# A change to a kernel

A Trainium2 kernel in raw Bass. Each change is traced through the code before it is run; then its result is given, and at the end why.

## The inputs

From the reference program:

~~~python
kernel_name = 'mk_conv_seq_d2_conv_nhwc256_r2_46553b'
~~~

The reference program's inputs, by name, type and shape:

~~~text
x: float32 [32, 56, 56, 128]
L0_conv_w1: float32 [1, 1, 128, 64]
L0_conv_g1: float32 [64]
L0_conv_b1: float32 [64]
L0_conv_m1: float32 [64]
L0_conv_v1: float32 [64]
L0_conv_w2: float32 [3, 3, 2, 64]
L0_conv_g2: float32 [64]
L0_conv_b2: float32 [64]
L0_conv_m2: float32 [64]
L0_conv_v2: float32 [64]
L0_conv_w3: float32 [1, 1, 64, 128]
L0_conv_g3: float32 [128]
L0_conv_b3: float32 [128]
L0_conv_m3: float32 [128]
L0_conv_v3: float32 [128]
L1_conv_norm1_w: float32 [128]
L1_conv_norm1_b: float32 [128]
L1_conv_qkv_w: float32 [384, 128]
L1_conv_proj_w: float32 [128, 128]
L1_conv_proj_b: float32 [128]
L1_conv_cpb_w1: float32 [256, 2]
L1_conv_cpb_b1: float32 [256]
L1_conv_cpb_w2: float32 [8, 256]
L1_conv_h_times: float32 []
L1_conv_pow_para: float32 []
L1_conv_ws_scalar: float32 []
L1_conv_ws_scalar2: float32 []
L1_conv_norm2_w: float32 [128]
L1_conv_norm2_b: float32 [128]
L1_conv_fc1_w: float32 [512, 128]
L1_conv_fc1_b: float32 [512]
L1_conv_fc2_w: float32 [128, 512]
L1_conv_fc2_b: float32 [128]
~~~

## The kernel

This version passes the check below. Parts that the changes do not touch are left out, as marked.

~~~python
import numpy as np
from collections import namedtuple
from contextlib import ExitStack
import concourse.bass as bass
from concourse import mybir
B, H, W, C = 32, 56, 56, 128
MID = 64
TAPS = 9
HEADS, D = 8, 16
WIN, SHIFT = 7, 3
N = WIN * WIN
STRIPS = H // WIN
WINS = W // WIN
PAIRS = WINS // 2
PT = 2 * N
ST = WINS * N
NS = B * STRIPS
QUADS = 4
QROWS = 64
HID = 4 * C
HC = HID // 128
REL = (2 * WIN - 1) ** 2
# ... lines 23 to 25 left out
ROWS = 8
CHUNKS = H // ROWS
CT = 2 * W
TILES = ROWS * W // CT
CHT = ROWS * W
HP = W + 2
BPAIRS = B // 2
LEAD = 5
MOVES = PAIRS + 1
# ... lines 35 to 40 left out
    img = np.zeros((H, W))
# ... lines 42 to 54 left out
    row = np.arange(PT) // N
# ... lines 56 to 63 left out
        self.fixed = isinstance(k, int)
        self.n = c if self.fixed else 2 * k + c
        self.u = c % 2
        self.half = c // 2 if self.fixed else k + c // 2
    def back(self, d):
        return Strip(self.k, self.c - d)
    def there(self):
        return not self.fixed or 0 <= self.c < NS
def wait(e, sem, value):
    if not isinstance(value, int) or value > 0:
        e.wait_ge(sem, value)
# ... lines 75 to 82 left out
def over_chunks(e, step, bias_steps):
    for c in range(CHUNKS + 2):
        step(0, c)
        bias_steps(c)
# ... lines 87 to 97 stand in the diff
    fp32r = mybir.dt.float32r
    ALU = mybir.AluOpType
    ACT = mybir.ActivationFunctionType
    AX = mybir.AxisListType
    ctx = ExitStack()
    with ctx:
        def sb(name, shape, dtype=fp32):
            return ctx.enter_context(nc.sbuf_tensor(name, shape, dtype))
# ... lines 106 to 111 stand in the diff
        vmask = sb("vmask_sb", [PT, HEADS, D])
# ... lines 113 to 121 stand in the diff
        b3 = sb("b3", [128, 4, C])
        b3_var, b3_rstd, b3_scale, b3_shift, b3_bias = [sb(f"b3_{i}", [128, C]) for i in range(5)]
        wqkv = sb("wqkv", [C, 3 * C])
# ... lines 125 to 136 stand in the diff
        par = sb("par", [2, 4])
# ... lines 138 to 140 left out
        t_prod, t_mag, t_sign, t_scaled, t_exp, t_pow, t_signed, tab = [sb(f"tab{i}", [2, REL]) for i in range(8)]
# ... lines 142 to 144 left out
        biasm = sb("biasm", [128, 2, QUADS, PAIRS, 2, N])
# ... lines 146 to 180 stand in the diff
        xct_ps = [sem(f"xct_ps{m}") for m in range(2)]
# ... lines 182 to 208 stand in the diff
        @block_.sync
        def _(sp):
            def conv_load_in(dst, src):
                CONV_LOADS.append(dst)
                sp.dma_start(dst, src).then_inc(conv_load, 16)
            def load(dst, src):
                LOADS.append(dst)
                sp.dma_start(dst, src).then_inc(wload, 16)
# ... lines 217 to 242 left out
                conv_load_in(w2raw[:, t, :], bass.AP(tensor=a["w2"].tensor, offset=t * 2 * MID,
                                                     ap=[[0, MID], [MID, 2], [1, MID]]))
# ... lines 245 to 249 left out
            load(vmask[:], a["vmask"].rearrange("p (h d) -> p h d", h=HEADS))
# ... lines 251 to 258 stand in the diff
            load(projb[:], everywhere("proj_b", PT))
# ... lines 260 to 302 left out
            def block(dram, img, r, c, nj):
                d = dram[img, bass.ds(r, WIN), c:c + nj, :]
                return d.rearrange("i j c -> j i c")
            def load_strip(img, s, u):
                n = STRIPS * img + s
                wait(sp, xn_sb, n - 1)
                wait(sp, res1_sb, n - 1)
                for p in range(PAIRS):
# ... lines 311 to 327 stand in the diff
                for s in range(STRIPS):
                    if s + LEAD < STRIPS:
# ... lines 330 to 344 stand in the diff
                    for i in range(CPB // 128):
                        mm = nc.tensor.matmul(bank[6][:, REL * i:REL * i + REL], cpbw1[:, 128 * i:128 * i + 128],
                                              tab[:], start=True, stop=True)
                    mm.then_inc(prep, 1)
# ... lines 349 to 365 left out
            def conv1(gp, c):
                n = CHUNKS * gp + c
                wait(pe, h1_sb, n)
                for m in range(2):
                    pe.wait_ge(xct_sb[m], n + 1)
                    mm = nc.tensor.matmul(bank[2][MID * m:MID * m + MID, 0:CHT], w1[:], xct[:, m, :],
                                          start=True, stop=True)
                mm.then_inc(conv1_ps, 1)
            def conv2(gp, c):
# ... lines 375 to 387 stand in the diff
                pe.wait_ge(h2_sb, n + 1)
                wait(pe, xc_summed, 2 * n)
                for m in range(2):
                    for t in range(TILES):
                        mm = nc.tensor.matmul(bank[4 + m][0:CT, C * t:C * t + C],
                                              h2[MID * m:MID * m + MID, c % 2, CT * t:CT * t + CT],
                                              w3[MID * m:MID * m + MID, :], start=True, stop=True)
                    mm.then_inc(conv3_ps[m], 1)
            def convs(gp, c):
# ... lines 397 to 403 left out
                    conv3(gp, c - 2)
# ... lines 405 to 410 stand in the diff
                for p in range(PAIRS):
                    mm = nc.tensor.transpose(ring[:, PT * p:PT * p + PT], src[:, p, :], ident[0:PT, 0:PT])
                mm.then_inc(full, 1)
            def values(t, j):
                wait(pe, b_out[j], b_before(t, 0))
# ... lines 416 to 424 left out
            def scores(t, r, i):
                pe.wait_ge(a_out, A_JOBS * t.n + 3)
                wait(pe, s_out, QUADS * (t.n - 1) + 2 * r + 2)
                for w in range(4 * i, 4 * i + 4):
                    p, v = divmod(w, 2)
                    for q in (2 * r, 2 * r + 1):
                        mm = nc.tensor.matmul(bank[q][QROWS * v:QROWS * v + QROWS, 2 * N * p:2 * N * p + 2 * N],
# ... lines 432 to 434 left out
                if i == 1:
# ... lines 436 to 489 stand in the diff
                if t3.there():
# ... lines 491 to 505 left out
                if t3.there():
                    hidden(t3, 3)
# ... lines 508 to 534 stand in the diff
            def step(name, *args, **kw):
                at(act, name)
                nc.scalar.activation(*args, **kw).then_inc(prep, 1)
# ... lines 538 to 556 left out
            act.wait_ge(prep, len(CONV_PREP))
            def xct_out(gp, c):
                n = CHUNKS * gp + c
                act.wait_ge(xct_ps[0], n + 1)
                wait(act, conv1_ps, n)
                nc.scalar.activation(xct[:, 0, :], bank[0][:, 0:CHT], ACT.Copy).then_inc(xct_sb[0], 1)
            def h1_out(gp, c):
                n = CHUNKS * gp + c
# ... lines 565 to 571 stand in the diff
                n = CHUNKS * gp + c
                act.wait_ge(conv2_ps, n + 1)
                wait(act, conv3_ps[1], n if c == 0 else CHUNKS * gp + max(c - 1, 0))
                nc.scalar.activation(h2[:, c % 2, :], bank[3][:, 0:CHT], ACT.Relu,
                                     scale=bn_scale[:, 1:2], bias=bn_bias[:, 1:2]).then_inc(h2_sb, 1)
# ... lines 577 to 599 left out
            def q_out(t):
                act.wait_ge(a_full, A_JOBS * t.n + 2)
                wait(act, s_full, 2 * t.n)
                nc.scalar.activation(qt[:, :, 0:N], RA[:, 0:ST].rearrange("c (w n) -> c w n", n=N),
                                     ACT.Copy).then_inc(a_out, 1)
            def k_out(t):
                act.wait_ge(a_full, A_JOBS * t.n + 3)
                for hh in range(2):
                    i = nc.scalar.activation(km[:, :, hh, :], RA[:, 0:ST].rearrange("c (w n) -> c w n", n=N),
                                             ACT.Identity, scale=headmask[:, hh:hh + 1])
# ... lines 610 to 640 stand in the diff
                    gelu(t3, 1)
# ... lines 642 to 647 left out
                if t1.there():
# ... lines 649 to 665 stand in the diff
            def step(name, f, *args, **kw):
# ... lines 667 to 683 stand in the diff
                    step("softplus", V.tensor_tensor, out=par_sp[:, 0:3], in0=par_pos[:, 0:3], in1=par_ln[:, 0:3],
# ... lines 685 to 688 left out
                    step("product", V.tensor_scalar, t_prod[:], coords[:], par_sp[:, 0:1], None, ALU.mult)
                if c == 4:
                    step("scaled", V.tensor_scalar, t_scaled[:], t_mag[:], par_sp[:, 1:2], 1e-6, ALU.mult, ALU.add)
                    step("exponent", V.tensor_copy, t_exp[:], sig[:].to_broadcast([2, REL]))
                if c == 5:
# ... lines 694 to 704 stand in the diff
                dve.wait_ge(xct_ps[1], n + 1)
                wait(dve, conv1_ps, n)
# ... lines 707 to 715 stand in the diff
                for m in range(2):
                    dve.wait_ge(conv3_ps[m], n + 1)
                    x_m = xc[:, c, m].rearrange("p t c -> p (t c)")
                    V.tensor_tensor(out=x_m, in0=bank[4 + m][0:CT, :], in1=x_m, op=ALU.add).then_inc(xc_summed, 1)
# ... lines 720 to 729 left out
            dve.wait_ge(tb_load, 16 * PT)
# ... lines 731 to 734 left out
            i.then_inc(biasm_done, 1)
# ... lines 736 to 748 stand in the diff
                        b = biasm[:, int(t.n % STRIPS == STRIPS - 1), q]
                    else:
                        b = biasm[:, bass.ds((t.half % (STRIPS // 2)) // (STRIPS // 2 - 1), 1), q]
# ... lines 752 to 801 stand in the diff
            def strips(t):
# ... lines 803 to 822 stand in the diff
                    x2_out(t1)
            over_strips(dve, strips)
        @block_.gpsimd
        def _(pool):
            P = nc.gpsimd
            def step(name, f, *args, **kw):
                at(pool, name)
                f(*args, **kw).then_inc(prep, 1)
            def tt(o, x, y_, op):
                return P.tensor_tensor(out=o, in0=x, in1=y_, op=op)
            step("half", P.memset, half[:], -0.5)
# ... lines 834 to 839 stand in the diff
                    ("b3", b3, b3_shift, b3_rstd, b3_scale, b3_bias, b3_var)):
# ... lines 841 to 846 left out
            def convs(gp, c):
                if c < CHUNKS:
# ... lines 849 to 851 left out
                    P.tensor_tensor(out=x_c, in0=x_c, in1=b3_bias[0:CT].unsqueeze(1).to_broadcast(
                        [CT, 2 * TILES, C]), op=ALU.add).then_inc(xc_biased, 1)
            def bias_steps(c):
                if c == 4:
                    step("power", tt, t_pow[:], t_scaled[:], t_exp[:], ALU.pow)
# ... lines 857 to 891 stand in the diff
                for r in range(2):
                    pool.wait_ge(max_done, 2 * t.n + r + 1)
                    s_r = sc[:, t.u, 2 * r:2 * r + 2].rearrange("p q k h m -> p (q k h) m")
# ... lines 895 to 906 stand in the diff
                    subtract(t)
                if ahead.there():
                    residual1(ahead)
            over_strips(pool, strips)
# ... lines 911 to 937 left out
~~~

## The check

Each version is built for the chip and then run in the instruction-level simulator with its race detector on. The run must end, and the outputs must be finite and agree with the reference within bounds. A version can fail by a data race, a semaphore race, a deadlock, NaN or inf, wrong values, a read of memory that it has not written, or a refusal by the build. The simulator fills memory that was never written with NaN and refuses most reads of bytes that still belong to an earlier tile.

## Change 1, to the kernel above

~~~diff
--- before.py
+++ after.py
@@ -87,11 +87,12 @@
     with e.Fori(1, BPAIRS) as gp:
         for c in range(CHUNKS + 2):
             step(gp, c)
-CONV_PREP = ["border", "half", "quarter", "relb_clear", "qt_clear",
+CONV_PREP = ["border", "half", "quarter", "relb_clear", "qt_clear", "st_clear",
              "bn_var", "bn_rstd", "bn_scale", "bn_shift", "bn_bias",
              "b3_var", "b3_rstd", "b3_scale", "b3_shift", "b3_bias", "w3", "w2", "w2_hi", "w2_lo"]
 BIAS_PREP = ["abs", "exp", "ln", "positive", "softplus", "denominator", "sigmoid", "recip", "product", "magnitude",
-             "sign", "scaled", "exponent", "power", "signed", "tab", "hidden_ps", "hidden", "table_ps", "table", "ones"]
+             "sign", "scaled", "exponent", "power", "signed", "tab", "hidden_ps", "hidden", "table_ps", "table",
+             "fc1_hi", "fc1_lo", "fc2_hi", "fc2_lo"]
 PREP = CONV_PREP + BIAS_PREP
 def program(nc, a, out):
     fp32 = mybir.dt.float32
@@ -106,6 +107,7 @@
         def sem(name):
             return ctx.enter_context(nc.semaphore(name))
         x1_dram = nc.dram_tensor("x1_scratch", (B, H + SHIFT, W, C), fp32, kind="Internal").ap()
+        wrap_dram = nc.dram_tensor("wrap_scratch", (B, WIN, W, C), fp32, kind="Internal").ap()
         tb_dram = nc.dram_tensor("tb_scratch", (HEADS, REL), fp32, kind="Internal").ap()
         ident = sb("ident_sb", [128, 128])
         headmask = sb("headmask_sb", [C, 2])
@@ -113,9 +115,6 @@
         winmask = sb("winmask_sb", [128, 2, PAIRS, N])
         groupmask = sb("groupmask_sb", [128, 2, MID])
         w1 = sb("w1_sb", [C, MID])
-        w2raw = sb("w2raw", [128, TAPS, MID])
-        w2 = sb("w2_sb", [128, TAPS, 2, MID])
-        w2_hi, w2_lo = [sb(f"w2_{i}", [128, TAPS, 2 * MID], fp32r) for i in ("hi", "lo")]
         w3 = sb("w3_sb", [128, C])
         bn = sb("bn", [128, 4, 2])
         bn_var, bn_rstd, bn_scale, bn_shift, bn_bias = [sb(f"bn_{i}", [128, 2]) for i in range(5)]
@@ -125,12 +124,12 @@
         wproj = sb("wproj", [C, C])
         projb = sb("projb", [PT, C])
         ln = sb("ln", [C, 4])
-        fc1 = sb("fc1", [C, HID])
         fc1b = sb("fc1b", [128, HC])
-        fc2 = sb("fc2", [128, HC, C])
         fc2b = sb("fc2b", [PT, C])
+        w2_parts, fc1_parts, fc2_parts = [[sb(f"{n}_{i}", shape, fp32r)[:] for i in ("hi", "lo")] for n, shape in (
+            ("w2", [128, TAPS, 2 * MID]), ("fc1", [C, HID]), ("fc2", [128, HC, C]))]
         half = sb("half", [128, C])
-        quarter = sb("quarter", [PT, PAIRS])
+        quarter = sb("quarter", [PT, 2, PAIRS])
         cpbw1 = sb("cpbw1", [2, CPB])
         cpbb1 = sb("cpbb1", [128, CPB // 128])
         cpbw2 = sb("cpbw2", [128, CPB // 128, HEADS])
@@ -146,35 +145,44 @@
         xc = sb("xc", [CT, CHUNKS, 2, TILES, C])
         xct = sb("xct", [C, 2, CHT])
         h1 = sb("h1", [128, 2, CHT])
-        h1_hi, h1_lo = [sb(f"h1_{i}", [128, HP, HP], fp32r) for i in ("hi", "lo")]
+        h1_parts = [sb(f"h1_{i}", [128, HP, HP], fp32r) for i in ("hi", "lo")]
         h2 = sb("h2", [128, 2, CHT])
         x1 = sb("x1", [PT, 2, PAIRS, C])
         xn = sb("xn", [PT, PAIRS, C])
         res1 = sb("res1", [PT, 2, PAIRS, C])
         res2 = sb("res2", [PT, 2, PAIRS, C])
-        st = [sb(f"stats{i}", [PT, PAIRS, 6]) for i in range(2)]
-        lnp = [sb(f"lnp{i}", [PT, 10, PAIRS]) for i in range(2)]
+        st = sb("st", [PT, 2, PAIRS, 6])
+        lnp = sb("lnp", [PT, 10, 2, PAIRS])
         xt = sb("xt", [C, WINS, 2, N])
         qt = sb("qt", [C, WINS, QROWS])
         km = sb("km", [C, WINS, 2, N])
-        vb = sb("vb", [PT, 2, WINS, HEADS, D + 1])
+        vb = sb("vb", [PT, 2, WINS, HEADS, D])
         sc = sb("sc", [128, 2, QUADS, PAIRS, 2, N])
         mx = sb("mx", [128, 2, 2, PAIRS, 2])
         pt = sb("pt", [PT, PAIRS, QUADS, 2 * QROWS])
-        rsum = sb("rsum", [128, PAIRS, HEADS])
-        on = sb("on", [128, PAIRS, C])
+        staging = sc[:].rearrange("p u q k h m -> p (u q k h m)")
+        w2raw, w2, fc1, fc2 = [staging[:, n0:n1] for n0, n1 in (
+            (0, TAPS * MID), (TAPS * MID, 3 * TAPS * MID),
+            (3 * TAPS * MID, 3 * TAPS * MID + HID), (3 * TAPS * MID + HID, 3 * TAPS * MID + 2 * HID))]
+        w2raw = w2raw.rearrange("p (t o) -> p t o", t=TAPS)
+        w2 = w2.rearrange("p (t o) -> p t o", t=TAPS)
+        fc2 = fc2.rearrange("p (c o) -> p c o", c=HC)
+        rsum, sums = [sb(i, [128, 2, 2, PAIRS, 2]) for i in ("rsum", "sums")]
         ot = sb("ot", [C, PAIRS, PT])
         x2 = sb("x2", [PT, PAIRS, C])
         z = sb("z", [PT, PAIRS, C])
         zt = sb("zt", [C, ST])
-        g = sb("g", [128, HC, ST])
+        zt_parts = [sb(f"zt_{i}", [C, ST], fp32r) for i in ("hi", "lo")]
+        g = sb("g", [128, 2, ST])
+        g_parts = [sb(f"g_{i}", [128, HC, ST], fp32r) for i in ("hi", "lo")]
+        yt = sb("yt", [C, ST])
         y = sb("y", [PT, 2, PAIRS, C])
         bank = [ctx.enter_context(nc.psum_tensor(f"bank{i}", [128, 512], fp32)) for i in range(8)]
         RA, RB, RC = bank[4], bank[5:7], bank[7]
         A_JOBS = 3
-        B_JOBS = 5
+        B_JOBS = 4
         SMALL = 6
-        C_JOBS = 6
+        C_JOBS = 5
         conv_load, wload, prep, tb_store, tb_load = sem("conv_load"), sem("wload"), sem("prep"), sem("tb_store"), sem("tb_load")
         xc_in = [sem(f"xc_in{c}") for c in range(CHUNKS)]
         xc_out = [sem(f"xc_out{c}") for c in range(CHUNKS)]
@@ -182,27 +190,27 @@
         xct_sb = [sem(f"xct_sb{m}") for m in range(2)]
         conv3_ps = [sem(f"conv3_ps{m}") for m in range(2)]
         xc_biased, xc_summed, xc_relu = sem("xc_biased"), sem("xc_summed"), sem("xc_relu")
-        h1_split = sem("h1_split")
+        h1_split, zt_split, g_split = sem("h1_split"), sem("zt_split"), sem("g_split")
         conv1_ps, h1_sb, conv2_ps, h2_sb = sem("conv1_ps"), sem("h1_sb"), sem("conv2_ps"), sem("h2_sb")
         biasm_done = sem("biasm_done")
         x1_in = [sem(f"x1_in{u}") for u in range(2)]
         y_out = [sem(f"y_out{u}") for u in range(2)]
+        wrapped = sem("wrapped")
         stats = [sem(f"stats_sem{i}") for i in range(2)]
-        small = [sem(f"small{i}") for i in range(2)]
+        small = sem("small")
         xn_sb, z_sb, res1_sb, res2_sb = sem("xn_sb"), sem("z_sb"), sem("res1_sb"), sem("res2_sb")
         a_full, a_out, c_full, c_out = sem("a_full"), sem("a_out"), sem("c_full"), sem("c_out")
+        hidden_full, hidden_out = sem("hidden_full"), sem("hidden_out")
         b_full = [sem(f"b_full{j}") for j in range(2)]
         b_out = [sem(f"b_out{j}") for j in range(2)]
         s_full, s_out, max_done, sub_done, exp_done = [sem(n) for n in
                                                        ("s_full", "s_out", "max_done", "sub_done", "exp_done")]
-        rsum_done = sem("rsum_done")
+        sums_done, rsum_done, divided = sem("sums_done"), sem("rsum_done"), sem("divided")
         CONV_LOADS, LOADS = [], []
         def b_before(t, job):
             if job == 0:
                 return B_JOBS * t.n - (B_JOBS - 1)
             return B_JOBS * t.n + job + (1 if t.back(-1).there() else 0)
-        def y_stored(u, n):
-            return 16 * MOVES * n + (16 * MOVES * (WIN - 1) * (n // (STRIPS // 2)) if u else 0)
         block_ = ctx.enter_context(nc.Block())
         def at(e, name):
             wait(e, prep, PREP.index(name))
@@ -251,8 +259,8 @@
             load(winmask[:].rearrange("p a k m -> p (a k m)"), a["winmask"])
             load(wqkv[:], a["qkv_wT"])
             load(wproj[:], a["proj_wT"])
-            load(fc1[:], a["fc1_wT"])
-            load(fc2[:], a["fc2_wT"].rearrange("(c p) n -> p c n", p=128))
+            load(fc1, a["fc1_wT"])
+            load(fc2, a["fc2_wT"].rearrange("(c p) n -> p c n", p=128))
             with nc.allow_non_contiguous_dma(reason="a few hundred elements, once"):
                 load(fc1b[:], a["fc1_b"].rearrange("(c p) -> p c", p=128))
                 load(cpbb1[:], a["cpb_b1"].rearrange("(c p) -> p c", p=128))
@@ -311,17 +319,19 @@
                     for c, j0, nj in columns(p):
                         sp.dma_start(x1[WIN * j0:WIN * (j0 + nj), u, p, :],
                                      block(x1_dram, img, WIN * s + SHIFT, c, nj)).then_inc(x1_in[u], 16)
-            def store_strip(img, s, u, last=False):
+            def store_strip(img, s, u):
                 sp.wait_ge(c_out, C_JOBS * (STRIPS * img + s + 1))
+                wraps = s == STRIPS - 1
+                dst, row = (wrap_dram, 0) if wraps else (out, WIN * s + SHIFT)
                 for p in range(PAIRS):
                     for c, j0, nj in columns(p):
-                        if not last:
-                            sp.dma_start(block(out, img, WIN * s + SHIFT, c, nj),
-                                         y[WIN * j0:WIN * (j0 + nj), u, p, :]).then_inc(y_out[u], 16)
-                            continue
-                        for i in range(WIN):
-                            rows = y[WIN * j0 + i:WIN * (j0 + nj - 1) + i + 1:WIN, u, p, :]
-                            sp.dma_start(out[img, (WIN * s + SHIFT + i) % H, c:c + nj, :], rows).then_inc(y_out[u], 16)
+                        sp.dma_start(block(dst, img, row, c, nj),
+                                     y[WIN * j0:WIN * (j0 + nj), u, p, :]).then_inc(y_out[u], 16)
+                if wraps:
+                    sp.wait_ge(y_out[u], 16 * MOVES * (STRIPS // 2) * (img + 1))
+                    below = WIN - SHIFT
+                    sp.dma_start(out[img, H - below:H], wrap_dram[img, 0:below]).then_inc(wrapped, 16)
+                    sp.dma_start(out[img, 0:SHIFT], wrap_dram[img, below:WIN]).then_inc(wrapped, 16)
             for s in range(LEAD):
                 load_strip(0, s, s % 2)
             with sp.Fori(0, B - 1) as img:
@@ -330,15 +340,21 @@
                         load_strip(img, s + LEAD, (s + LEAD) % 2)
                     else:
                         load_strip(img + 1, s + LEAD - STRIPS, (s + LEAD) % 2)
-                    store_strip(img, s, s % 2, s == STRIPS - 1)
+                    store_strip(img, s, s % 2)
             for s in range(STRIPS):
                 if s + LEAD < STRIPS:
                     load_strip(B - 1, s + LEAD, (s + LEAD) % 2)
-                store_strip(B - 1, s, s % 2, s == STRIPS - 1)
+                store_strip(B - 1, s, s % 2)
             for u in range(2):
-                sp.wait_ge(y_out[u], y_stored(u, NS // 2))
+                sp.wait_ge(y_out[u], 16 * MOVES * (NS // 2))
+            sp.wait_ge(wrapped, 32 * B)
         @block_.tensor
         def _(pe):
+            def product(dst, left, right, start=True, stop=True):
+                (l_hi, l_lo), (r_hi, r_lo) = left, right
+                nc.tensor.matmul(dst, l_hi, r_hi, start=start, stop=False)
+                nc.tensor.matmul(dst, l_hi, r_lo, start=False, stop=False)
+                return nc.tensor.matmul(dst, l_lo, r_hi, start=False, stop=stop)
             def bias_steps(c):
                 if c == 6:
                     at(pe, "hidden_ps")
@@ -375,13 +391,11 @@
                 n = CHUNKS * gp + c
                 pe.wait_ge(h1_split, n + (2 if c < CHUNKS - 1 else 1))
                 wait(pe, h2_sb, n)
-                parts = ((w2_hi, h1_hi), (w2_hi, h1_lo), (w2_lo, h1_hi))
                 for t in range(TAPS):
                     dy, dx = divmod(t, 3)
-                    for k, (w_part, h_part) in enumerate(parts):
-                        mm = nc.tensor.matmul(bank[3][:, 0:CHT], w_part[:, t],
-                                              h_part[:, ROWS * c + dy:ROWS * c + dy + ROWS, dx:dx + W],
-                                              start=t == 0 and k == 0, stop=t == TAPS - 1 and k == len(parts) - 1)
+                    mm = product(bank[3][:, 0:CHT], [w[:, t] for w in w2_parts],
+                                 [h[:, ROWS * c + dy:ROWS * c + dy + ROWS, dx:dx + W] for h in h1_parts],
+                                 t == 0, t == TAPS - 1)
                 mm.then_inc(conv2_ps, 1)
             def conv3(gp, c):
                 n = CHUNKS * gp + c
@@ -405,6 +419,7 @@
                 if 1 <= c <= CHUNKS:
                     conv2(gp, c - 1)
             over_chunks(pe, convs, bias_steps)
+            pe.wait_ge(prep, len(PREP))
             pe.wait_ge(h2_sb, CHUNKS * BPAIRS)
             pe.wait_ge(xc_summed, 2 * CHUNKS * BPAIRS)
             def to_channels(ring, src, full):
@@ -436,54 +451,64 @@
                     mm.then_inc(s_full, 1)
             def probs_t(t, j):
                 if j == 0:
-                    pe.wait_ge(exp_done, t.n + 1)
+                    pe.wait_ge(divided, 2 * t.n + 2)
                 wait(pe, b_out[j % 2], b_before(t, 1 + j // 2))
                 for q in range(QUADS):
                     mm = nc.tensor.transpose(RB[j % 2][0:PT, 128 * q:128 * q + 128],
                                              sc[:, t.u, q, j].rearrange("p h m -> p (h m)"), ident[:])
                 mm.then_inc(b_full[j % 2], 1)
             def attend(t, j):
-                for i in range(2):
-                    wait(pe, b_out[i], b_before(t, 3 if i == j or j == 1 else 2))
-                o = RB[j][:, 0:2 * HEADS * (D + 1)].rearrange("p (k q n) -> p k q n", k=2, q=QUADS)
-                for k in range(2):
-                    for v in range(2):
-                        w = 2 * (2 * j + k) + v
-                        for q in range(QUADS):
-                            mm = nc.tensor.matmul(o[QROWS * v:QROWS * v + QROWS, k, q],
-                                                  pt[:, 2 * j + k, q, QROWS * v:QROWS * v + QROWS],
-                                                  vb[:, t.u, w, 2 * q:2 * q + 2].rearrange("p h d -> p (h d)"),
-                                                  start=True, stop=True)
-                mm.then_inc(b_full[j], 1)
-            def attention_out(t):
+                wait(pe, b_out[0], b_before(t, 3))
+                wait(pe, b_out[1], b_before(t, 2 + j))
+                for w in range(4 * j, 4 * j + 4):
+                    p, v = divmod(w, 2)
+                    for q in range(QUADS):
+                        mm = nc.tensor.matmul(RB[0][32 * q:32 * q + 32, N * w:N * w + N],
+                                              vb[:, t.u, w, 2 * q:2 * q + 2].rearrange("p h d -> p (h d)"),
+                                              pt[:, p, q, QROWS * v:QROWS * v + N], start=True, stop=True)
+                if j == 1:
+                    mm.then_inc(b_full[0], 1)
+            def projection(t):
                 wait(pe, b_out[0], b_before(t, 4))
-                wait(pe, b_out[1], b_before(t, 4))
-                for p in range(PAIRS):
-                    mm = nc.tensor.transpose(RB[0][:, 128 * p:128 * p + 128], on[:, p, :], ident[:])
-                mm.then_inc(b_full[0], 1)
-            def projection(t):
-                wait(pe, b_out[0], b_before(t, 5))
                 for p in range(PAIRS):
                     mm = nc.tensor.matmul(RB[1][0:PT, C * p:C * p + C], ot[:, p, :], wproj[:],
                                           start=True, stop=True)
                 mm.then_inc(b_full[1], 1)
             def hidden(t, j):
-                wait(pe, c_out, C_JOBS * t.n + 1 + j)
-                nc.tensor.matmul(RC[:, 0:ST], fc1[:, 128 * j:128 * j + 128], zt[:],
-                                 start=True, stop=True).then_inc(c_full, 1)
-            def mlp_out(t, pairs):
-                wait(pe, c_out, C_JOBS * t.n + 5)
-                for p in pairs:
-                    for c in range(HC):
-                        mm = nc.tensor.matmul(RC[0:PT, C * p:C * p + C], g[:, c, PT * p:PT * p + PT],
-                                              fc2[:, c, :], start=c == 0, stop=c == HC - 1)
-                if PAIRS - 1 in pairs:
+                pe.wait_ge(zt_split, t.n + 1)
+                if j % 2 == 0:
+                    ring, full = RC, c_full
+                    wait(pe, c_out, C_JOBS * t.n + 1 + j // 2)
+                else:
+                    ring, full = RA, hidden_full
+                    ahead = min(t.n + 4, NS) if t.fixed else t.n + 4
+                    wait(pe, a_out, A_JOBS * ahead)
+                    wait(pe, hidden_out, 2 * t.n + j // 2)
+                product(ring[:, 0:ST], [w[:, 128 * j:128 * j + 128] for w in fc1_parts],
+                        [z[:] for z in zt_parts]).then_inc(full, 1)
+            def mlp_out(t, r):
+                pe.wait_ge(g_split, HC * t.n + 2 * r + 2)
+                wait(pe, c_out, C_JOBS * t.n + 3)
+                for c in (2 * r, 2 * r + 1):
+                    mm = product(RC[:, 0:ST], [w[:, c, :] for w in fc2_parts], [g_[:, c, :] for g_ in g_parts],
+                                 c == 0, c == HC - 1)
+                if r == 1:
                     mm.then_inc(c_full, 1)
+            def mlp_to_tokens(t):
+                pe.wait_ge(c_out, C_JOBS * t.n + 4)
+                for p in range(PAIRS):
+                    mm = nc.tensor.transpose(RC[0:PT, C * p:C * p + C], yt[:, PT * p:PT * p + PT], ident[:])
+                mm.then_inc(c_full, 1)
             def strips(t):
                 ahead, t1, t2, t3 = t.back(-1), t.back(1), t.back(2), t.back(3)
                 if t.there():
                     pe.wait_ge(a_out, A_JOBS * t.n + 1)
                     project(t, 0)
+                if t3.there():
+                    pe.wait_ge(z_sb, t3.n + 1)
+                    wait(pe, c_out, C_JOBS * t3.n)
+                    to_channels(RC, z, c_full)
+                if t.there():
                     values(t, 0)
                     project(t, 1)
                     values(t, 1)
@@ -508,27 +533,24 @@
                 if t1.there():
                     probs_t(t1, 2)
                     probs_t(t1, 3)
+                if t3.there():
+                    mlp_out(t3, 0)
+                if t1.there():
                     attend(t1, 0)
                 if t3.there():
-                    mlp_out(t3, (0, 1))
+                    mlp_out(t3, 1)
                 if t1.there():
                     attend(t1, 1)
-                if t3.there():
-                    mlp_out(t3, (2,))
-                if t1.there():
-                    attention_out(t1)
                 if ahead.there():
                     pe.wait_ge(xn_sb, ahead.n + 1)
                     wait(pe, a_out, A_JOBS * ahead.n)
+                    if t3.there():
+                        pe.wait_ge(hidden_out, 2 * t3.n + 2)
                     to_channels(RA, xn, a_full)
                 if t3.there():
-                    mlp_out(t3, (3,))
+                    mlp_to_tokens(t3)
                 if t1.there():
                     projection(t1)
-                if t2.there():
-                    pe.wait_ge(z_sb, t2.n + 1)
-                    wait(pe, c_out, C_JOBS * t2.n)
-                    to_channels(RC, z, c_full)
             over_strips(pe, strips)
         @block_.scalar
         def _(act):
@@ -565,7 +587,7 @@
                 act.wait_ge(conv1_ps, n + 1)
                 wait(act, h1_split, n - 1 if c else n)
                 ps, norm = bank[2][:, 0:CHT], {"scale": bn_scale[:, 0:1], "bias": bn_bias[:, 0:1]}
-                nc.scalar.activation(h1_hi[:, 1 + ROWS * c:1 + ROWS * c + ROWS, 1:1 + W],
+                nc.scalar.activation(h1_parts[0][:, 1 + ROWS * c:1 + ROWS * c + ROWS, 1:1 + W],
                                      ps.rearrange("p (r w) -> p r w", w=W), ACT.Relu, **norm)
                 nc.scalar.activation(h1[:, c % 2], ps, ACT.Relu, **norm).then_inc(h1_sb, 1)
             def h2_out(gp, c):
@@ -610,31 +632,39 @@
                 i.then_inc(a_out, 1)
             def zt_out(t):
                 act.wait_ge(c_full, C_JOBS * t.n + 1)
-                nc.scalar.activation(zt[:], RC[:, 0:ST], ACT.Identity, scale=ln[:, 2:3],
-                                     bias=ln[:, 3:4]).then_inc(c_out, 1)
+                for dst in (zt_parts[0], zt):
+                    i = nc.scalar.activation(dst[:], RC[:, 0:ST], ACT.Identity, scale=ln[:, 2:3], bias=ln[:, 3:4])
+                i.then_inc(c_out, 1)
             def gelu(t, j):
-                act.wait_ge(c_full, C_JOBS * t.n + 2 + j)
-                nc.scalar.activation(g[:, j, :], RC[:, 0:ST], ACT.Gelu, bias=fc1b[:, j:j + 1]).then_inc(c_out, 1)
+                ring, full, out_, n = ((RC, c_full, c_out, C_JOBS * t.n + 2 + j // 2) if j % 2 == 0 else
+                                       (RA, hidden_full, hidden_out, 2 * t.n + 1 + j // 2))
+                act.wait_ge(full, n)
+                wait(act, g_split, HC * t.n + j - 1)
+                for dst in (g_parts[0][:, j], g[:, j % 2]):
+                    i = nc.scalar.activation(dst, ring[:, 0:ST], ACT.Gelu, bias=fc1b[:, j:j + 1])
+                i.then_inc(out_, 1)
+            def yt_out(t):
+                act.wait_ge(c_full, C_JOBS * t.n + 4)
+                nc.scalar.activation(yt[:], RC[:, 0:ST], ACT.Copy).then_inc(c_out, 1)
             def pt_out(t, j):
                 act.wait_ge(b_full[j % 2], b_before(t, 1 + j // 2) + 1)
                 nc.scalar.activation(pt[:, j].rearrange("p q n -> p (q n)"), RB[j % 2][0:PT, :],
                                      ACT.Copy).then_inc(b_out[j % 2], 1)
             def ot_out(t):
-                act.wait_ge(b_full[0], b_before(t, 4) + 1)
-                wait(act, b_full[1], b_before(t, 4))
-                nc.scalar.activation(ot[:].rearrange("c p (v n) -> c (p v) n", v=2),
-                                     RB[0][:].rearrange("c (w n) -> c w n", n=64)[:, :, 0:N],
+                act.wait_ge(b_full[0], b_before(t, 3) + 1)
+                nc.scalar.activation(ot[:].rearrange("c p n -> c (p n)"), RB[0][:, 0:ST],
                                      ACT.Copy).then_inc(b_out[0], 1)
-            def exponentials(t):
-                for r in range(2):
-                    act.wait_ge(sub_done, 2 * t.n + r + 1)
-                    half_sc = sc[:, t.u, 2 * r:2 * r + 2].rearrange("p q k h m -> p (q k h m)")
-                    i = nc.scalar.activation(half_sc, half_sc, ACT.Exp)
-                i.then_inc(exp_done, 1)
+            def exponentials(t, r):
+                act.wait_ge(sub_done, 2 * t.n + r + 1)
+                half_sc = sc[:, t.u, 2 * r:2 * r + 2].rearrange("p q k h m -> p (q k h m)")
+                nc.scalar.activation(half_sc, half_sc, ACT.Exp).then_inc(exp_done, 1)
             def strips(t):
                 ahead, t1, t2, t3 = t.back(-1), t.back(1), t.back(2), t.back(3)
                 if t.there():
                     q_out(t)
+                if t3.there():
+                    zt_out(t3)
+                if t.there():
                     k_out(t)
                 if t3.there():
                     gelu(t3, 0)
@@ -649,17 +679,19 @@
                     pt_out(t1, 2)
                     pt_out(t1, 3)
                 if t.there():
-                    exponentials(t)
+                    exponentials(t, 0)
+                if t3.there():
+                    yt_out(t3)
                 if t1.there():
                     ot_out(t1)
                 if ahead.there():
                     xt_out(ahead)
-                if t2.there():
-                    zt_out(t2)
+                if t.there():
+                    exponentials(t, 1)
             over_strips(act, strips)
         def norm_stats(i, t, src):
             for p in range(PAIRS):
-                ins = nc.vector.bn_stats(st[i][:, p, :], src[:, p, :])
+                ins = nc.vector.bn_stats(st[:, i, p, :], src[:, p, :])
             ins.then_inc(stats[i], 1)
         @block_.vector
         def _(dve):
@@ -667,17 +699,22 @@
                 at(dve, name)
                 f(*args, **kw).then_inc(prep, 1)
             V = nc.vector
+            def rest(trailing, x, leading):
+                return V.tensor_tensor(out=trailing, in0=x, in1=leading.bitcast(fp32), op=ALU.subtract)
+            def split_weights(name, w, parts):
+                step(f"{name}_hi", V.tensor_copy, parts[0], w)
+                at(dve, f"{name}_lo")
+                rest(parts[1], w, parts[0]).then_inc(prep, 1)
             at(dve, "border")
-            V.memset(h1_hi[:].bitcast(fp32), 0.0)
-            V.memset(h1_lo[:].bitcast(fp32), 0.0).then_inc(prep, 1)
+            for h in h1_parts:
+                i = V.memset(h[:].bitcast(fp32), 0.0)
+            i.then_inc(prep, 1)
             at(dve, "w2")
             for t in range(TAPS):
-                i = V.tensor_tensor(out=w2[:, t], in0=w2raw[:, t].unsqueeze(1).to_broadcast([128, 2, MID]),
+                i = V.tensor_tensor(out=w2[:, t].rearrange("p (m o) -> p m o", m=2), in0=w2raw[:, t].unsqueeze(1).to_broadcast([128, 2, MID]),
                                     in1=groupmask[:], op=ALU.mult)
             i.then_inc(prep, 1)
-            w2_flat = w2[:].rearrange("p t m o -> p t (m o)")
-            step("w2_hi", V.tensor_copy, w2_hi[:], w2_flat)
-            step("w2_lo", V.tensor_tensor, out=w2_lo[:], in0=w2_flat, in1=w2_hi[:].bitcast(fp32), op=ALU.subtract)
+            split_weights("w2", w2, w2_parts)
             def bias_steps(c):
                 if c == 2:
                     step("positive", V.tensor_scalar, par_pos[:, 0:3], par[:, 0:3], 0.0, None, ALU.max)
@@ -694,11 +731,8 @@
                     step("signed", V.tensor_tensor, out=t_signed[:], in0=t_sign[:], in1=t_pow[:], op=ALU.mult)
                     step("tab", V.tensor_scalar, tab[:], t_signed[:], ws2_recip[:], None, ALU.mult)
                 if c == 8:
-                    at(dve, "ones")
-                    for u in range(2):
-                        i = V.tensor_copy(vb[:, u, :, :, D],
-                                          vmask[:, :, 0].unsqueeze(1).to_broadcast([PT, WINS, HEADS]))
-                    i.then_inc(prep, 1)
+                    split_weights("fc1", fc1, fc1_parts)
+                    split_weights("fc2", fc2, fc2_parts)
             dve.wait_ge(prep, len(CONV_PREP))
             def xct_out(gp, c):
                 n = CHUNKS * gp + c
@@ -707,9 +741,8 @@
                 V.tensor_copy(xct[:, 1, :], bank[1][:, 0:CHT]).then_inc(xct_sb[1], 1)
             def h1_rest(gp, c):
                 dve.wait_ge(h1_sb, CHUNKS * gp + c + 1)
-                rows, cols = slice(1 + ROWS * c, 1 + ROWS * c + ROWS), slice(1, 1 + W)
-                V.tensor_tensor(out=h1_lo[:, rows, cols], in0=h1[:, c % 2].rearrange("p (r w) -> p r w", w=W),
-                                in1=h1_hi[:, rows, cols].bitcast(fp32), op=ALU.subtract).then_inc(h1_split, 1)
+                hi, lo = [h[:, 1 + ROWS * c:1 + ROWS * c + ROWS, 1:1 + W] for h in h1_parts]
+                rest(lo, h1[:, c % 2].rearrange("p (r w) -> p r w", w=W), hi).then_inc(h1_split, 1)
             def sum_out(gp, c):
                 n = CHUNKS * gp + c
                 dve.wait_ge(xc_biased, n + 1)
@@ -736,13 +769,22 @@
             dve.wait_ge(biasm_done, 1)
             def v_out(t, j):
                 dve.wait_ge(b_full[j], b_before(t, 0) + 1 if t.c or not t.fixed else 1)
-                V.tensor_tensor(out=vb[:, t.u, 4 * j:4 * j + 4, :, 0:D],
+                V.tensor_tensor(out=vb[:, t.u, 4 * j:4 * j + 4],
                                 in0=RB[j][0:PT, :].rearrange("p (w h d) -> p w h d", w=4, h=HEADS),
                                 in1=vmask[:].unsqueeze(1).to_broadcast([PT, 4, HEADS, D]),
                                 op=ALU.mult).then_inc(b_out[j], 1)
-            def biased(t):
-                for q in range(QUADS):
-                    dve.wait_ge(s_full, 2 * t.n + q // 2 + 1)
+            def zt_rest(t):
+                dve.wait_ge(c_out, C_JOBS * t.n + 1)
+                rest(zt_parts[1][:], zt[:], zt_parts[0][:]).then_inc(zt_split, 1)
+            def g_rest(t, j):
+                if j % 2 == 0:
+                    dve.wait_ge(c_out, C_JOBS * t.n + 2 + j // 2)
+                else:
+                    dve.wait_ge(hidden_out, 2 * t.n + 1 + j // 2)
+                rest(g_parts[1][:, j], g[:, j % 2], g_parts[0][:, j]).then_inc(g_split, 1)
+            def biased(t, r):
+                dve.wait_ge(s_full, 2 * t.n + r + 1)
+                for q in (2 * r, 2 * r + 1):
                     if t.u == 0:
                         b = biasm[:, 0, q]
                     elif t.fixed:
@@ -752,50 +794,49 @@
                         b = b.rearrange("p o k h m -> p (o k) h m")
                     V.tensor_tensor(out=sc[:, t.u, q].rearrange("p k h m -> p (k h m)"), in0=bank[q][:, 0:ST],
                                     in1=b.rearrange("p k h m -> p (k h m)"), op=ALU.add).then_inc(s_out, 1)
-            def maxima(t):
-                wait(dve, sub_done, 2 * t.n)
-                for r in range(2):
-                    dve.wait_ge(s_out, QUADS * t.n + 2 * r + 2)
-                    V.reduce_max(mx[:, r].rearrange("p q k h -> p (q k h)"),
-                                 sc[:, t.u, 2 * r:2 * r + 2].rearrange("p q k h m -> p (q k h) m"),
-                                 AX.X).then_inc(max_done, 1)
-            def normalise(t, j):
-                dve.wait_ge(b_full[j], b_before(t, 3) + 1)
-                wait(dve, b_full[0], b_before(t.back(1), 5) if not (t.fixed and t.c == 0) else 0)
-                o = RB[j][:, 0:2 * HEADS * (D + 1)].rearrange("p (k h d) -> p k h d", k=2, h=HEADS)
-                V.reciprocal(rsum[:, 2 * j:2 * j + 2, :], o[:, :, :, D]).then_inc(rsum_done, 1)
-                dve.wait_ge(rsum_done, 2 * t.n + j + 1)
-                V.tensor_tensor(out=on[:, 2 * j:2 * j + 2, :].rearrange("p k (h d) -> p k h d", h=HEADS),
-                                in0=o[:, :, :, 0:D],
-                                in1=rsum[:, 2 * j:2 * j + 2, :].unsqueeze(3).to_broadcast([128, 2, HEADS, D]),
-                                op=ALU.mult).then_inc(b_out[j], 1)
+            def maxima(t, r):
+                wait(dve, sub_done, 2 * (t.n - 1) + r + 1)
+                dve.wait_ge(s_out, QUADS * t.n + 2 * r + 2)
+                V.reduce_max(mx[:, r].rearrange("p q k h -> p (q k h)"),
+                             sc[:, t.u, 2 * r:2 * r + 2].rearrange("p q k h m -> p (q k h) m"),
+                             AX.X).then_inc(max_done, 1)
+            def row_sums(t, r):
+                dve.wait_ge(exp_done, 2 * t.n + r + 1)
+                V.reduce_sum(sums[:, r].rearrange("p q k h -> p (q k h)"),
+                             sc[:, t.u, 2 * r:2 * r + 2].rearrange("p q k h m -> p (q k h) m"),
+                             AX.X).then_inc(sums_done, 1)
+                dve.wait_ge(sums_done, 2 * t.n + r + 1)
+                wait(dve, divided, 2 * (t.n - 1) + r + 1)
+                V.reciprocal(rsum[:, r].rearrange("p q k h -> p (q k h)"),
+                             sums[:, r].rearrange("p q k h -> p (q k h)")).then_inc(rsum_done, 1)
             def x1_stats(t):
                 dve.wait_ge(x1_in[t.u], 16 * MOVES * (t.half + 1))
-                wait(dve, small[0], SMALL * t.n)
+                wait(dve, small, SMALL * t.n)
                 norm_stats(0, t, x1[:, t.u])
-            def norm(i, t, src, dst, done):
-                dve.wait_ge(small[i], SMALL * t.n + SMALL)
+            def norm(i, round_, src, dst, done):
+                dve.wait_ge(small, SMALL * round_ + SMALL)
                 for p in range(PAIRS):
-                    ins = V.tensor_scalar(dst[:, p, :], src[:, p, :], lnp[i][:, 8, p:p + 1], lnp[i][:, 9, p:p + 1],
+                    ins = V.tensor_scalar(dst[:, p, :], src[:, p, :], lnp[:, 8, i, p:p + 1], lnp[:, 9, i, p:p + 1],
                                           ALU.mult, ALU.add)
                 ins.then_inc(done, 1)
             def x1_norm(t):
                 wait(dve, a_full, A_JOBS * (t.n - 1) + 1)
-                norm(0, t, x1[:, t.u], xn, xn_sb)
+                norm(0, t.n, x1[:, t.u], xn, xn_sb)
             def x2_norm(t):
                 wait(dve, c_full, C_JOBS * (t.n - 1) + 1)
-                norm(1, t, x2, z, z_sb)
+                norm(1, t.n + 3, x2, z, z_sb)
             def x2_out(t):
-                dve.wait_ge(b_full[1], b_before(t, 4) + 1)
+                dve.wait_ge(b_full[1], b_before(t, 3) + 1)
                 dve.wait_ge(res1_sb, t.n + 1)
                 wait(dve, res2_sb, t.n)
                 V.tensor_tensor(out=x2[:].rearrange("p k c -> p (k c)"), in0=RB[1][0:PT, :],
                                 in1=res1[:, t.u].rearrange("p k c -> p (k c)"), op=ALU.add).then_inc(b_out[1], 1)
-                dve.wait_ge(b_out[1], b_before(t, 5))
+                dve.wait_ge(b_out[1], b_before(t, 4))
+                dve.wait_ge(small, SMALL * (t.n + 3))
                 norm_stats(1, t, x2)
             def y_sum(t):
-                dve.wait_ge(c_full, C_JOBS * t.n + 6)
-                wait(dve, y_out[t.u], y_stored(t.u, t.half))
+                dve.wait_ge(c_full, C_JOBS * t.n + 5)
+                wait(dve, y_out[t.u], 16 * MOVES * t.half)
                 dve.wait_ge(res2_sb, t.n + 1)
                 V.tensor_tensor(out=y[:, t.u].rearrange("p k c -> p (k c)"), in0=RC[0:PT, :],
                                 in1=res2[:, t.u].rearrange("p k c -> p (k c)"), op=ALU.add).then_inc(c_out, 1)
@@ -803,20 +844,36 @@
                 ahead, t1, t2, t3 = t.back(-1), t.back(1), t.back(2), t.back(3)
                 if t.there():
                     v_out(t, 0)
+                if t3.there():
+                    zt_rest(t3)
+                if t.there():
+                    v_out(t, 1)
+                if t1.there():
+                    row_sums(t1, 1)
                 if ahead.there():
                     x1_stats(ahead)
                 if t.there():
-                    v_out(t, 1)
+                    biased(t, 0)
+                if t3.there():
+                    g_rest(t3, 0)
+                if t.there():
+                    maxima(t, 0)
+                if t3.there():
+                    g_rest(t3, 1)
+                if t.there():
+                    biased(t, 1)
+                if t3.there():
+                    g_rest(t3, 2)
+                if t.there():
+                    maxima(t, 1)
+                if t3.there():
+                    g_rest(t3, 3)
                 if t2.there():
                     x2_norm(t2)
                 if ahead.there():
                     x1_norm(ahead)
                 if t.there():
-                    biased(t)
-                    maxima(t)
-                if t1.there():
-                    normalise(t1, 0)
-                    normalise(t1, 1)
+                    row_sums(t, 0)
                 if t3.there():
                     y_sum(t3)
                 if t1.there():
@@ -834,6 +891,7 @@
             step("quarter", P.memset, quarter[:], 0.25)
             step("relb_clear", P.memset, relb[:], 0.0)
             step("qt_clear", P.memset, qt[:], 0.0)
+            step("st_clear", P.memset, st[:], 0.0)
             pool.wait_ge(conv_load, 16 * len(CONV_LOADS))
             for n, v, shift_, rstd_, scale_, bias_, q in (
                     ("bn", bn, bn_shift, bn_rstd, bn_scale, bn_bias, bn_var),
@@ -857,35 +915,41 @@
             pool.wait_ge(prep, len(CONV_PREP))
             over_chunks(pool, convs, bias_steps)
             pool.wait_ge(prep, len(PREP))
-            def factors(i, t, x):
-                _, mean_e, dev_e, _, mean_o, dev_o = [st[i][:, :, k] for k in range(6)]
-                sum_, dif, dev, dif2, dev_eps, dif4, var, negm, rstd, shift = [lnp[i][:, k] for k in range(10)]
-                pool.wait_ge(stats[i], t.n + 1)
+            def factors(t):
+                ahead, t2, before = t.back(-1), t.back(2), SMALL * (t.n + 1)
+                _, mean_e, dev_e, _, mean_o, dev_o = [st[:, :, :, k] for k in range(6)]
+                sum_, dif, dev, dif2, dev_eps, dif4, var, negm, rstd, shift = [lnp[:, k] for k in range(10)]
+                half_ = half[0:PT, 0:2 * PAIRS].rearrange("p (i k) -> p i k", i=2)
+                if ahead.there():
+                    pool.wait_ge(stats[0], ahead.n + 1)
+                if t2.there():
+                    pool.wait_ge(stats[1], t2.n + 1)
                 tt(sum_, mean_e, mean_o, ALU.add)
                 tt(dif, mean_e, mean_o, ALU.subtract)
-                tt(dev, dev_e, dev_o, ALU.add).then_inc(small[i], 1)
-                pool.wait_ge(small[i], SMALL * t.n + 1)
+                tt(dev, dev_e, dev_o, ALU.add).then_inc(small, 1)
+                pool.wait_ge(small, before + 1)
                 tt(dif2, dif, dif, ALU.mult)
                 P.tensor_scalar(dev_eps, dev, 1.0 / C, LN_EPS, ALU.mult, ALU.add)
-                tt(negm, sum_, half[0:PT, 0:PAIRS], ALU.mult).then_inc(small[i], 1)
-                pool.wait_ge(small[i], SMALL * t.n + 2)
-                tt(dif4, dif2, quarter[:], ALU.mult).then_inc(small[i], 1)
-                pool.wait_ge(small[i], SMALL * t.n + 3)
-                tt(var, dif4, dev_eps, ALU.add).then_inc(small[i], 1)
-                pool.wait_ge(small[i], SMALL * t.n + 4)
-                wait(pool, x, t.n)
-                tt(rstd, var, half[0:PT, 0:PAIRS], ALU.pow).then_inc(small[i], 1)
-                pool.wait_ge(small[i], SMALL * t.n + 5)
-                tt(shift, negm, rstd, ALU.mult).then_inc(small[i], 1)
+                tt(negm, sum_, half_, ALU.mult).then_inc(small, 1)
+                pool.wait_ge(small, before + 2)
+                tt(dif4, dif2, quarter[:], ALU.mult).then_inc(small, 1)
+                pool.wait_ge(small, before + 3)
+                tt(var, dif4, dev_eps, ALU.add).then_inc(small, 1)
+                pool.wait_ge(small, before + 4)
+                wait(pool, xn_sb, min(ahead.n, NS) if ahead.fixed else ahead.n)
+                wait(pool, z_sb, t2.n)
+                tt(rstd, var, half_, ALU.pow).then_inc(small, 1)
+                pool.wait_ge(small, before + 5)
+                tt(shift, negm, rstd, ALU.mult).then_inc(small, 1)
             def add_bias(res, src, bias, done):
                 P.tensor_tensor(out=res, in0=src, in1=bias[:].unsqueeze(1).to_broadcast([PT, PAIRS, C]),
                                 op=ALU.add).then_inc(done, 1)
             def residual1(t):
                 pool.wait_ge(stats[0], t.n + 1)
-                wait(pool, b_out[1], b_before(t.back(2), 5) if t.back(2).there() else 0)
+                wait(pool, b_out[1], b_before(t.back(2), 4) if t.back(2).there() else 0)
                 add_bias(res1[:, t.u], x1[:, t.u], projb, res1_sb)
             def residual2(t):
-                pool.wait_ge(b_out[1], b_before(t, 5))
+                pool.wait_ge(b_out[1], b_before(t, 4))
                 wait(pool, c_out, C_JOBS * (t.n - 1))
                 add_bias(res2[:, t.u], x2[:], fc2b, res2_sb)
             def subtract(t):
@@ -895,12 +959,19 @@
                     m_r = mx[:, r].rearrange("p q k h -> p (q k h)").unsqueeze(2)
                     P.tensor_tensor(out=s_r, in0=s_r, in1=m_r.to_broadcast([128, 2 * HEADS, N]),
                                     op=ALU.subtract).then_inc(sub_done, 1)
+            def divide(t):
+                for r in range(2):
+                    pool.wait_ge(rsum_done, 2 * t.n + r + 1)
+                    p_r = sc[:, t.u, 2 * r:2 * r + 2].rearrange("p q k h m -> p (q k h) m")
+                    r_r = rsum[:, r].rearrange("p q k h -> p (q k h)").unsqueeze(2)
+                    P.tensor_tensor(out=p_r, in0=p_r, in1=r_r.to_broadcast([128, 2 * HEADS, N]),
+                                    op=ALU.mult).then_inc(divided, 1)
             def strips(t):
-                ahead, t2 = t.back(-1), t.back(2)
-                if t2.there():
-                    factors(1, t2, z_sb)
-                if ahead.there():
-                    factors(0, ahead, xn_sb)
+                ahead, t1, t2 = t.back(-1), t.back(1), t.back(2)
+                if t1.there():
+                    divide(t1)
+                if ahead.there() or t2.there():
+                    factors(t)
                 if t2.there():
                     residual2(t2)
                 if t.there():
~~~

### Trace

1. Hunks in order.
   - `CONV_PREP` gains `st_clear`; `BIAS_PREP` swaps `ones` for `fc1_hi, fc1_lo, fc2_hi, fc2_lo`.
   - `wrap_dram` is new. `w2raw`, `w2`, `fc1`, `fc2` become views of `sc`. fp32r pairs appear for fc1, fc2, zt and g, plus `yt`.
   - `st` and `lnp` merge; `vb` loses its ones column; `on` goes; `sums` arrives. `B_JOBS` becomes 4, `C_JOBS` 5.
   - New semaphores: `zt_split, g_split, wrapped, hidden_full, hidden_out, sums_done, divided`; one `small`.
   - SP: wrapped strips go through DRAM scratch.
   - PE: `product`, `attend` into RB[0], odd `hidden` into RA, transposed MLP, z transpose moved one round later.
   - ACT, DVE, Pool: matching splits, row sums, `divide`, joint `factors`.

2. Staging in `sc`. The row is 2·4·4·2·49 = 3136 elements. The views end at 1728 + 512 + 512 = 2752, so they fit without overlap. Could `biased(0)` overwrite fc2 before it is split? `biased` waits on `s_full`, raised by PE after `pe.wait_ge(prep, len(PREP))`, which includes `fc2_lo`. That closes it. The wait on `wload` is not printed; `fc1_hi` sits behind `abs`…`table` in the prep chain, which already consume loaded parameters, and with these unordered loads on one semaphore a wait is only meaningful at the full count.

3. Prep order. Pool runs half, quarter, relb_clear, qt_clear, st_clear, matching the list. `split_weights` runs at c == 8, reached since `range(CHUNKS + 2)` ends at 8. `_hi` increments, then `_lo` waits for it before reading. Any SP line naming a prep entry is left out.

4. Space. Removed: 2304 + 4608 + 2048 + 2048 (staged), 512 (vb), 2048 (on), 3136 (g) = 16704 bytes. Added: 8192 (fc parts), 3136, 12544, 1568, about 150 = about 25590. Growth is about 8.9 KB. The visible tensors come to roughly 200 KB plus a few hidden tables, against about 212,992 usable bytes. The exact total cannot be formed; it looks to fit.

5. Wrap stores. Strip 7 has u = 1 and MOVES = 5. After image 0, y_out[1] has received 4·80 = 320, and the wait asks 16·5·4·1 = 320, the exact total issued, so every store has landed before the scratch is read. Rows 0:4 go to out 52:56 and rows 4:7 to out 0:3. `wrapped` ends at 32·32. DVE's `16 * MOVES * t.half` is also an exact total, because the next same-u store needs that `y_sum` first.

6. Layer norm rounds. Round t uses counts 6(t+1) to 6(t+2). At t = -1, st[1] is zero from `st_clear`, variance is eps, and the power is finite. `x1_norm(ahead)` waits 6·ahead + 6 = 6(t+2); `x2_norm(t2)` waits 6(t2+3)+6 = 6(t+2). Can `x2_out(t1)` overwrite st[1] while round t reads it? It waits 6(t1+3) = 6(t+2), the end of that round. `x1_stats(ahead)` waits 6(t+1), the end of the previous one. `rstd` waits for `xn_sb` and `z_sb` from the last norms. Last: t = NS+1 still runs for t2 = NS-1, and `min(ahead.n, NS)` keeps the wait reachable.

7. Bank 5/6 jobs. Per strip, bank 0 carries values, probs 0, probs 2, attend; bank 1 carries values, probs 1, probs 3, projection: four each. Before values(t), t + 3(t-1) = 4t-3 jobs are done, as `b_before` says. `attend(t,0)` reads pt[:,0:2]; b_out[0] at job 3 covers probs 0 and 2, b_out[1] at job 2 covers probs 1. `attend(t,1)` waits job 3 for probs 3. `ot_out` dropped a wait on `b_full[1]`: can it overwrite `ot` under projection(t-1)? values(t+1) and attend wait b_out[1] past x2_out(t-1), which waited on that projection. Closed.

8. `attend` operands: stationary [98,32], moving [98,49], output 32 partitions at 32q, columns 49w to 392. The Trainium skill's TensorE page allows column tiles at 0/32/64/96. Every matmul has start and stop, so clearing written-bits harms no sum here. Output row 32q+16h+d is the channel; column 49w+n is the token. `vmask` selects the head rows, so the product is the attention output already transposed.

9. Softmax. `exp_done` is 2t+r+1, `rsum` waits `divided` 2(t-1)+r+1, and `divide` waits `rsum_done`. `sums` has no explicit reuse wait: exp(t,r) needs subtract(t), after divide(t-1) on Pool, which waited for both reciprocals. `probs_t` waits `divided` ≥ 2t+2. The `sc` slot returns through PE's later `s_full`.

10. MLP counts. c_full: z, hidden 0, hidden 2, mlp_out, tokens = 5. c_out: zt, gelu 0, gelu 2, yt, y = 5. RA: hidden(t3,1) asks a_out ≥ 3(t3+4) = 3(t+1), after `k_out(t)`; hidden 3 asks for gelu 1; the next xn transpose asks hidden_out ≥ 2·t3+2. `gelu(j)` waits g_split 4n+j-1, exactly g_rest(j-2) finished. `g_parts` reuse follows the earlier mlp_out through c_full. RC's accumulation spans `attend`, but that uses bank 5, so its start flags cannot clear RC's bits (PSUM page: one bank × quadrants).

11. Cycles between engines? In round t, DVE `row_sums(t1,1)` needs exp from ACT's previous round. g_rest(0) needs gelu 0, which needs zt_rest, earlier on DVE. gelu 2 needs g_rest(0), hence scores(t,0), which do not wait on gelu 2 in the printed waits. subtract(t) needs divide, factors and maxima, all upstream. exp(t,0) precedes yt_out; tokens, y_sum and x2_out follow. The middle order of PE (lines 491–505) and ACT (642–647) is left out; the printed tail, with hidden 3 before probs 2, fits.

12. fp32r operands. `zt_out` and `gelu` write the rounded copy first and the exact copy second, incrementing on the second; ScalarE is strict FIFO by the skill. `rest` reads through a fp32 bitcast. The lo·lo term dropped is negligible.

13. No fault is found. The riskiest new access is odd `hidden` sharing RA with the projections, closed by `wait(pe, a_out, A_JOBS * ahead)` and the `hidden_out` wait before the next transpose. Residual risk is space and the left-out orders. The forecast is a pass.

Verdict before the run: it passes the check (chance of passing: 82 in 100).

### Result

The version failed with a data race.

~~~text
RaceCondition: Single-core race (core 0)
WRITE(x2) without proper synchronization with prior op READ(x2) which is DVE instruction #9426, but this WRITE is only synchronized with DVE instructions through #9425.
Prior Instruction I-5076 : DVE TensorScalarPtr wait:S[small]>=1548 out=[dt.float32@z_set:[[512, 98], [1, 128]]] in=[dt.float32@x2_set:[[512, 98], [1, 128]], dt.float32@lnp_set+68:[[80, 98], [1, 1]], dt.float32@lnp_set+76:[[80, 98], [1, 1]]] op0=AluOpType.mult reverse0=False op1=AluOpType.add reverse1=False apply_transpose=False is_tensor_scalar_addr=False is_scalar_tensor_tensor=False is_tensor_tensor_scan=False negate_second_output=False 
Current Instruction I-5087 : DVE TensorTensor wait:S[res2_sb]>=255 out=[dt.float32@x2_set:[[512, 98], [1, 512]]] in=[dt.float32@bank6_set:[[512, 98], [1, 512]], dt.float32@res1_set+512:[[1024, 98], [1, 512]]] op=AluOpType.add  update:S[b_out1]++1
~~~

## Trying a fix

The reader is `x2_norm`: its `small` wait 1548 = 6·(t2+3)+6 gives t2 = 254, and offset 68 = 8·8+4 gives p = 0. The writer is `x2_out`; `res2_sb` 255 gives t1 = 255. Thus t is 256 = NS. The removed `normalise(t1, ...)` waited on `rsum_done` between these instructions, covering earlier DVE work. Other rounds still have `x1_norm(ahead)` feeding PE, or `row_sums(t, 0)` with its `sums_done` wait. Round NS has neither. `y_sum(t3)` inherits order only through `g_rest(t3, 3)`, just before `x2_norm`; transposing z a round later gives no help. `res2_sb` covers Pool's read, but not that of `x2_norm`. The repair must order all PAIRS reads before the overwrite. `z_sb` ≥ t.n in `x2_out` does so in every round.

~~~diff
--- before.py
+++ after.py
@@ -830,4 +830,5 @@
                 dve.wait_ge(res1_sb, t.n + 1)
                 wait(dve, res2_sb, t.n)
+                wait(dve, z_sb, t.n)
                 V.tensor_tensor(out=x2[:].rearrange("p k c -> p (k c)"), in0=RB[1][0:PT, :],
                                 in1=res1[:, t.u].rearrange("p k c -> p (k c)"), op=ALU.add).then_inc(b_out[1], 1)
~~~

Before `x2_out(t1)`, DVE has issued `x2_norm` for strips 0 to t1.n-1, so `z_sb` reaches exactly t1.n without a cycle. Its last increment covers all four reads; the next comes after the wait. No memory is added. The drain rounds' other reuses of z, lnp, st, res2 and RC are closed by their printed waits. Remaining risk is the unexecuted tail, the final drain and the numerical comparison. Chance of passing: 90 in 100.

The patched version passed the check.

The pass covers the added `z_sb` wait in every round, the drain and the final comparison; the patched version was not run on a chip. It cures the ordering fault that the check reported: DVE's own completion count now stands between reads and overwrite. The body of `over_strips` is left out, so that it issues the rounds in order is inferred from the printed waits; the passing run agrees with it. No part of the change is lost, and the printed lines show no other place to mend.

## Why change 1 failed

The deciding rule comes from the message: program order on DVE does not count as synchronisation, so a write by one DVE instruction after a read of the same bytes by another needs a completion wait or an explicit drain between them. A chip would likely be unharmed: the Trainium skill calls VectorE strict FIFO and `y_sum` stands between. This is inferred, since no version was run on a chip.

The trace in hindsight. No step visited the reuse of `x2` by DVE itself. Step 6 came closest: it asked "Can `x2_out(t1)` overwrite st[1] while round t reads it?" and closed that for the statistics, without asking the same of `x2`. Step 11 looked for cycles only.

It was left unchecked that the self-wait's stand-in, `row_sums(t, 0)`, sits under `if t.there():`. Walking the printed DVE `strips` with t = NS would have shown it: after `x2_norm(t2)` come only `y_sum(t3)` and `x2_out(t1)`, and none of the latter's three opening waits depends on `z_sb` reaching t1.n.

Step 13's "No fault is found" therefore fails. The byte and job counts of steps 4, 6 and 10 recount correctly.

To carry over. When a software-pipelined change deletes a block that waited on its own engine's semaphore, list which earlier reads and writes that wait covered. Then walk the fill and drain rounds, where a conditional replacement wait may not be issued, under a checker that demands explicit ordering on one engine.
